# A change to a kernel

A Trainium2 kernel in raw Bass. Each change is traced through the code before it is run; then its result is given, and at the end why.

## The kernel

This version passes the check below. Parts that the changes do not touch are left out, as marked.

~~~python
import concourse.bass as bass
from concourse import mybir
from contextlib import ExitStack
def two_layer_gnn_kernel(nc, x, src, dst, type16, type32, weight0, basis, coeff, self_weight, bias, out):
    f32, i32 = mybir.dt.float32, mybir.dt.int32
    ALU, ACT, AX = mybir.AluOpType, mybir.ActivationFunctionType, mybir.AxisListType
    N, D = x.shape
    E = src.shape[0]
    R = (weight0.shape[0], coeff.shape[0])
    NB = basis.shape[0]
    P = 128
    D1 = D + 1
    TT = 50
    NP = N // TT
    assert NP * TT == N and NP <= P
    CH = 10
    NCH = TT // CH
    CP = CH // 2
    GT = 16
    GE = GT * P
    G = -(-E // GE)
# ... lines 22 to 27 stand in the diff
    HALVES = [KEYS[l] // COLS for l in range(2)]
    RC = COLS // NW
    M = [D1, D]
    MP = [D1, 2 * D]
    assert HALVES == [1, 2]
    BANKT = 4
    UNITS = GT // BANKT
    HB = 4
    SPAN = P
    MAXW = (N - 1) // NW + 1
    MAXV = (N - 1) // SPAN + 1
    VBITS = MAXV.bit_length()
    ROW = 80
    NO_EDGE = -1000000
    EPS = 1e-5
    table = [nc.dram_tensor(f"table{l}", (P * TT, D), f32, kind="Internal").ap() for l in range(2)]
    table_v = [table[l].rearrange("(p t) f -> p (t f)", p=P) for l in range(2)]
    x_v = x.rearrange("(p t) f -> p (t f)", t=TT)
    out_v = out.rearrange("(p t) f -> p (t f)", t=TT)
    ctx = ExitStack()
    with ctx:
        def sb(name, shape, dt=f32):
            return ctx.enter_context(nc.sbuf_tensor(name, shape, dt))
        def sem(name):
            return ctx.enter_context(nc.semaphore(name))
        def sems(name):
# ... lines 54 to 65 stand in the diff
        gath = sb("gath", [P, 2, GT, ROW])
        idx = sb("idx", [P, 2, GT], i32)
        onehot = sb("onehot", [P, 2, 2048])
        agg = sb("agg", [P, RC, GT, NW])
        natx = sb("natx", [P, 2048])
        keyw = sb("keyw", [P, GT])
        iotaK = [sb(f"iotaK{l}", [P, HALVES[l], RC, NW]) for l in range(2)]
        iotaS = sb("iotaS", [P, SPAN])
        slot = sb("slot", [P, G])
        slotw = sb("slotw", [P, 1])
        slotv = sb("slotv", [P, 1])
        slothot = sb("slothot", [P, SPAN])
        y = sb("y", [P, D1])
        ident = sb("ident", [P, P])
        rep = sb("rep", [GT, P])
        rowf = sb("rowf", [1, 3, P])
        rows = sb("rows", [1, 3, P], i32)
        BASE, WINS, SPANS = range(3)
        COUNTS = 1
        tmin = sb("tmin", [P, GT])
        tmax = sb("tmax", [P, GT])
        trel = sb("trel", [P, GT])
        tminT = sb("tminT", [GT, P])
        gm = sb("gm", [P, 8])
        GMIN, GMAX, GW, GV = range(4)
        gi = sb("gi", [P, 2], i32)
        gj = sb("gj", [P, 2], i32)
# ... lines 93 to 98 stand in the diff
        var = sb("var", [P, CH])
        std = sb("std", [P, CH])
        rstd = sb("rstd", [P, CH])
        sq = sb("sq", [P, CH, D])
        rdeg = sb("rdeg", [P, TT])
        nat = [onehot[0:G, 0, :], agg[0:G, :, :, :].rearrange("p r c n -> p (r c n)"), onehot[0:G, 1, :],
# ... lines 105 to 123 stand in the diff
        s_w = sem("s_w")
        s_basis = sem("s_basis")
        s_id0 = sem("s_id0")
        s_ident = sem("s_ident")
        s_rep = sem("s_rep")
        s_lane = sem("s_lane")
        s_const = sem("s_const")
        s_issue = sem("s_issue")
        s_srcf = sem("s_srcf")
        s_srcps = sem("s_srcps")
        s_srcT = sem("s_srcT")
        s_setup = sem("s_setup")
        s_keys = sem("s_keys")
        s_keyps = sem("s_keyps")
        s_keyT = sem("s_keyT")
        s_gm = sem("s_gm")
        s_tminps = sem("s_tminps")
        s_tminT = sem("s_tminT")
        s_rowps = sem("s_rowps")
        s_rows = sem("s_rows")
        s_cops = sem("s_cops")
# ... lines 145 to 153 stand in the diff
        s_keyw = sems("s_keyw")
        s_hot = sems("s_hot")
        s_tiles = sems("s_tiles")
        s_agg = sems("s_agg")
        s_yps = sems("s_yps")
        s_y = sems("s_y")
        s_slotw = sems("s_slotw")
        s_slotv = sems("s_slotv")
        s_slothot = sems("s_slothot")
        s_spanstep = sems("s_spanstep")
        s_span = sems("s_span")
# ... lines 165 to 184 stand in the diff
            def zero(self):
                self.eng.reg_mov(self.reg, 0)
            def add(self, n):
                self.eng.reg_add(self.reg, self.reg, n)
            def value(self):
                return self.eng.snap(self.reg, min_val=0, max_val=self.high)
        def group_counts(eng, g):
            both = eng.value_load(rows[0:1, COUNTS, bass.ds(g, 1)], min_val=0, max_val=MAXW << VBITS | MAXV)
            wins = eng.snap(both >> VBITS, min_val=1, max_val=MAXW)
            spans = eng.snap(both & ((1 << VBITS) - 1), min_val=1, max_val=MAXV)
            return wins, spans
# ... lines 196 to 205 stand in the diff
                sp.dma_start(t[0:96, :], arr[0:96 * GE].rearrange("(g e) -> g e", e=GE)).then_inc(s, 16)
                sp.dma_start(t[96:G - 1, :], arr[96 * GE:(G - 1) * GE].rearrange("(g e) -> g e", e=GE))\
# ... lines 208 to 229 stand in the diff
            nc.gpsimd.affine_select(out=ident[:, :], in_=ident[:, :], compare_op=ALU.not_equal, fill=1.0, base=0,
                                    pattern=[[-1, P]], channel_multiplier=1).then_inc(s_ident, 1)
            nc.gpsimd.affine_select(out=rep[:, :], in_=rep[:, :], compare_op=ALU.is_ge, fill=0.0, base=0,
                                    pattern=[[1, P]], channel_multiplier=-NW).then_inc(s_rep, 1)
            pool.wait_ge(s_rep, 1)
            nc.gpsimd.affine_select(out=rep[:, :], in_=rep[:, :], compare_op=ALU.is_ge, fill=0.0, base=NW - 1,
                                    pattern=[[-1, P]], channel_multiplier=NW).then_inc(s_rep, 1)
            nc.gpsimd.iota(lane[:, :], [[0, 1]], base=0, channel_multiplier=1).then_inc(s_lane, 1)
            for l in range(2):
                nc.gpsimd.iota(iotaK[l][:, :, :, :], [[RC, HALVES[l]], [1, RC], [R[l], NW]], base=0, channel_multiplier=0,
                               allow_small_or_imprecise_dtypes=True).then_inc(s_const, 1)
            nc.gpsimd.iota(iotaS[:, :], [[1, SPAN]], base=0, channel_multiplier=0,
# ... lines 242 to 248 stand in the diff
                            out=gath[:, b, c, 0:D], out_offset=None, in_=table[l],
                            in_offset=bass.IndirectOffsetOnAxis(ap=idx[:, b, c:c + 1], axis=0))\
                            .then_inc(s_gath[l][b], 16)
                pool.wait_ge(s_store[l], 16 * NCH)
                for b in range(2):
                    pool.wait_ge(s_idx[l], b + 1)
                    gather_group(b, GT)
                def gather_again(g, b, tiles):
                    pool.wait_ge(s_group[l], g - 1)
                    pool.wait_ge(s_idx[l], g + 1)
                    pool.sem_inc(s_issue, 1)
                    gather_group(b, tiles)
                with pool.Fori(1, G // 2 - 1) as i:
                    for b in range(2):
                        gather_again(i * 2 + b, b, GT)
                gather_again(G - 2, 0, GT)
# ... lines 265 to 326 stand in the diff
                    nc.scalar.activation(idx[:, b, :], srcT[:, bass.ds(g, 1), :].rearrange("p a c -> p (a c)"),
                                         ACT.Copy).then_inc(s_idx[l], 1)
                def aggregates(g):
                    wins, spans = group_counts(act, g)
                    with act.Fori(0, wins):
                        k = act_wins.value()
                        for u in range(UNITS):
                            if u == 0:
                                act.wait_ge(s_y[l], k + 1)
                            act.wait_ge(s_tiles[l], k * UNITS + (u + 1))
                            nc.scalar.activation(agg[0:MP[l], :, u * BANKT:(u + 1) * BANKT, :]
                                                 .rearrange("p r c n -> p c r n"),
                                                 ps[0:MP[l], u, :].rearrange("p (c r n) -> p c r n", c=BANKT, r=RC),
                                                 ACT.Copy).then_inc(s_agg[l], 1)
# ... lines 341 to 355 stand in the diff
                with act.Fori(0, G // 2 - 1) as i:
                    for b in range(2):
                        senders(i * 2 + (b + 2), b, (i + 1) * (16 * GT))
# ... lines 359 to 365 stand in the diff
            pe_spans = Count(pe, "pe_spans", MAXW * MAXV * G)
            def turn_edges(a, bank, done):
                for c in range(GT):
                    last = nc.tensor.transpose(ps_flat[:, bank * 512 + c * P:bank * 512 + c * P + G],
                                               nat[a][:, c * P:(c + 1) * P], ident[0:G, 0:G])
                last.then_inc(done, 1)
            pe.wait_ge(s_ident, 1)
            pe.wait_ge(s_srcf, 1)
            turn_edges(SRC, 0, s_srcps)
            pe.wait_ge(s_basis, 32)
            nc.tensor.transpose(ps[0:NB, 4, 0:R[1]], co[:, :], ident[0:R[1], 0:R[1]]).then_inc(s_cops, 1)
            pe.wait_ge(s_coT, 1)
            bas_v = bas.rearrange("b (i o) -> b o i", o=D)
            for o in range(D):
                for half in range(2):
                    last = nc.tensor.matmul(ps_flat[half * D:(half + 1) * D, 2048 + o * RC:2048 + (o + 1) * RC],
                                            bas_v[:, o, :], coT[:, half * RC:(half + 1) * RC], start=True, stop=True)
            last.then_inc(s_w1ps, 1)
# ... lines 384 to 439 stand in the diff
                        pe.wait_ge(s_gath[l][b], gathers)
                        k = pe_wins.value()
                        for c in range(GT):
                            u, i = divmod(c, BANKT)
                            if i == 0:
                                pe.wait_ge(s_agg[l], k * UNITS + (u + 1))
                            if c % (GT // HB) == 0:
                                pe.wait_ge(s_hot[l], k * HB + (c // (GT // HB) + 1))
                            for half in range(HALVES[l]):
                                last = nc.tensor.matmul(ps[half * D:half * D + M[l], u, i * COLS:(i + 1) * COLS],
                                                        gath[:, b, c, 0:M[l]],
                                                        hot_v[l][:, c, half * COLS:(half + 1) * COLS],
                                                        start=True, stop=True)
                            if i == BANKT - 1:
                                last.then_inc(s_tiles[l], 1)
                        pe.wait_ge(s_agg[l], k * UNITS + 2 * UNITS)
                        pe.wait_ge(s_y[l], k + 1)
                        for r in range(RC):
                            last = nc.tensor.matmul(ps_y[l], agg[0:MP[l], r, :, :].rearrange("i c n -> i (c n)"),
                                                    W[l][:, r, :], start=(r == 0), stop=(r == RC - 1))
                        last.then_inc(s_yps[l], 1)
                        with pe.Fori(0, spans):
                            a = pe_spans.value()
                            pe.wait_ge(s_y[l], k + 2)
                            pe.wait_ge(s_slothot[l], a + 1)
                            nc.tensor.matmul(ps_acc[l], y[:, 0:M[l]], slothot[:, :], start=True, stop=True)\
                                .then_inc(s_span[l], 1)
                            pe_spans.add(1)
                        pe_wins.add(1)
                    pe.wait_ge(s_span[l], pe_spans.value())
                    pe.sem_inc(s_group[l], 1)
                pe_wins.zero()
                pe_spans.zero()
                with pe.Fori(0, G // 2 - 1) as i:
                    for b in range(2):
# ... lines 475 to 487 stand in the diff
                nc.vector.memset(keyT[l][:, G:G + 1, :], -1.0).then_inc(s_keypad, 1)
            dve_wins = Count(dve, "dve_wins", MAXW * G)
# ... lines 490 to 536 stand in the diff
            setup.step(nc.vector.tensor_scalar(trel[0:G, :], tmin[0:G, :], gm[0:G, GMIN:GMIN + 1], None, ALU.subtract))
            setup.step(nc.vector.tensor_reduce(out=gi[0:G, 0:1], in_=tmax[0:G, :], axis=AX.X, op=ALU.max))
            setup.step(nc.vector.tensor_tensor(gi[0:G, 1:2], gm[0:G, GMAX:GMAX + 1], gm[0:G, GMIN:GMIN + 1],
                                               ALU.subtract))
            for j, n in enumerate((NW, SPAN)):
# ... lines 542 to 603 stand in the diff
                dve_spans.zero()
                def build_onehot():
                    HC = GT // HB
                    for i in range(HB):
                        nc.vector.tensor_tensor(
                            hot_v[l][:, i * HC:(i + 1) * HC, :],
                            iotaK[l][:, :, :, :].rearrange("p (a h) r n -> p a (h r n)", a=1)
                            .broadcast_to([P, HC, KEYS[l]]),
                            keyw[:, i * HC:(i + 1) * HC].rearrange("p (c a) -> p c a", a=1)
                            .broadcast_to([P, HC, KEYS[l]]), ALU.is_equal).then_inc(s_hot[l], 1)
# ... lines 614 to 619 stand in the diff
                    dve.wait_ge(s_slotw[l], dve_wins.value() + g + 1)
                    nc.vector.tensor_copy(slotw[:, :], slot[:, bass.ds(g, 1)]).then_inc(s_slotw[l], 1)
                    with dve.Fori(0, wins) as w:
                        k = dve_wins.value()
                        dve.wait_ge(s_slotw[l], k + g + 2)
                        dve.wait_ge(s_spanstep[l], dve_spans.value() + 1)
                        nc.vector.tensor_copy(slotv[:, :], slotw[:, :]).then_inc(s_slotv[l], 1)
                        dve.wait_ge(s_slotv[l], k + 1)
                        nc.vector.tensor_scalar(slotw[:, :], slotw[:, :], float(NW), None, ALU.add)\
                            .then_inc(s_slotw[l], 1)
                        dve.wait_ge(s_hot[l], k * HB + HB)
                        with dve.If(w + 1 < wins):
                            nc.vector.tensor_scalar(keyw[:, :], keyw[:, :], float(-KEYS[l]), None, ALU.add)\
                                .then_inc(s_keyw[l], 1)
                        with dve.Else():
                            nc.vector.tensor_copy(keyw[:, :], keyT[l][:, bass.ds(g + 1, 1), :]
# ... lines 636 to 641 left out
                        with dve.Fori(0, spans) as v:
                            a = dve_spans.value()
# ... lines 644 to 647 left out
                            nc.vector.tensor_scalar(slotv[:, :], slotv[:, :], float(-SPAN), None, ALU.add)\
                                .then_inc(s_spanstep[l], 1)
                            dve.wait_ge(s_span[l], a + 1)
                            dve.wait_ge(s_acc[l], a + 1)
                            start = nc.s_assert_within(
                                base + v * SPAN, 0, N - 1,
                                skip_runtime_bounds_check_because="it is at most the group's largest receiver")
                            win = accT[0:M[l], bass.ds(start, SPAN)]
                            nc.vector.tensor_tensor(win, win, ps_acc[l], ALU.add).then_inc(s_acc[l], 1)
                            dve_spans.add(1)
# ... lines 658 to 667 stand in the diff
_INS = ["x", "src", "dst", "edge_type_16", "edge_type_32", "L0_gnn_weight", "L1_gnn_basis", "L1_gnn_coeff",
        "L1_gnn_self_weight", "L1_gnn_bias"]
def kernel(**inputs):
    import numpy as np
    import concourse.bacc as bacc
    from concourse import mybir as mb
    from concourse.bass_utils import run_bass_kernel_spmd
    nc = bacc.Bacc("TRN2", target_bir_lowering=False, num_devices=1)
    arrays, args = {}, []
# ... lines 677 to 685 left out
~~~

## The check

Each version is built for the chip and then run in the instruction-level simulator with its race detector on. The run must end, and the outputs must be finite and agree with the reference within bounds. A version can fail by a data race, a semaphore race, a deadlock, NaN or inf, wrong values, a read of memory that it has not written, or a refusal by the build. The simulator fills memory that was never written with NaN and refuses most reads of bytes that still belong to an earlier tile. The race detector takes semaphore waits and drains, with what follows from them, as order. Queue order serves between TensorE's matmuls and transposes, except in the row-tile case below; on another engine it does not order a compute instruction's write after an earlier compute instruction's read, whatever the distance. It also counts as data races, when nothing orders them, two engines on one PSUM bank and 32-partition quadrant, reads included; two matmuls from different row tiles of one tiling mode into one bank and quadrant; and two Pool instructions in which different Q7 cores both read or both write the same 16 partitions, the cores being counted from each operand's start partition. A wait on an engine's compute instruction covers its earlier compute instructions. Most reads of SBUF or PSUM bytes last written under another tensor's name are refused, padding included.

## Change 1, to the kernel above

~~~diff
--- before.py
+++ after.py
@@ -22,6 +22,7 @@
     assert G % 2 == 0
     LASTE = E - (G - 1) * GE
     LASTT = -(-LASTE // P)
+    REST = -LASTE % P
     NW = P // GT
     KEYS = [NW * R[l] for l in range(2)]
     COLS = 128
@@ -54,12 +55,10 @@
             return [sem(f"{name}{l}") for l in range(2)]
         xs = sb("xs", [P, TT, D])
         h = sb("h", [P, TT, D])
-        hc = sb("hc", [P, CH, D])
-        hT = sb("hT", [P, CP, P])
+        hT = sb("hT", [P, TT // 2, P])
         accT = sb("accT", [D1, P * TT])
-        accC = sb("accC", [D1, CH, P])
         W = [sb("W0", [D1, R[0], D1]), sb("W1", [P, RC, D])]
-        selfW = sb("selfW", [P, D])
+        selfW = sb("selfW", [P, P])
         biasB = sb("biasB", [P, 1, D])
         srcT = sb("srcT", [P, G, GT])
         keyT = [sb(f"keyT{l}", [P, G + 1, GT]) for l in range(2)]
@@ -93,6 +92,7 @@
         lane = sb("lane", [P, 1], i32)
         lane8i = sb("lane8i", [P, 1], i32)
         lane8 = sb("lane8", [P, 1])
+        bas = sb("bas", [NB, D * D])
         coT = sb("coT", [NB, R[1]])
         co = sb("co", [R[1], NB])
         mean = sb("mean", [P, CH])
@@ -105,19 +105,22 @@
                natx[0:G, :]]
         nat_i = [t.bitcast(i32) for t in nat]
         SRC, DST, T16, T32 = range(4)
-        bas = accT[0:NB, 0:D * D]
         hot_v = [onehot[:, :, :].rearrange("p a n -> p (a n)")[:, 0:GT * KEYS[l]]
                  .rearrange("p (c k) -> p c k", c=GT) for l in range(2)]
         ps = ctx.enter_context(nc.psum_tensor("ps", [P, 8, 512], f32))
         ps_flat = ps[:, :, :].rearrange("p b n -> p (b n)")
         ps_y = [ps[:, 4, 0:M[l]] for l in range(2)]
         ps_acc = [ps[0:M[l], 5, 0:SPAN] for l in range(2)]
-        ps_hT = ps_flat[:, 6 * 512:6 * 512 + CP * P]
-        ps_out = ps[:, 0:2, 0:480].rearrange("p b (t n) -> p b t n", n=96)
-        ps_self = ps[:, 2:4, 0:CP * D]
+        ps_out = [ps[:, 2 * i:2 * i + 2, 0:480].rearrange("p b (t n) -> p b t n", n=96) for i in range(2)]
+        ps_hT = [ps_flat[:, (4 + 2 * i) * 512:(4 + 2 * i) * 512 + CP * P] for i in range(2)]
+        ps_self = ps_flat[:, 0:TT * D]
+        ps_rel = ps[0:GT, 6, 0:G]
+        ps_slot = ps[:, 6, P:P + G]
+        ps_rows = ps[0:1, 7, 0:3 * P]
+        accT_t = accT[:, :].rearrange("d (p t) -> d t p", t=TT)
         s_pad = sem("s_pad")
-        s_xzero = sem("s_xzero")
-        s_x = sem("s_x")
+        s_xzero = [sem("s_xzero_first"), sem("s_xzero_rest")]
+        s_x = [sem("s_x_first"), sem("s_x_rest")]
         s_src = sem("s_src")
         s_edges = sem("s_edges")
         s_wzero = sem("s_wzero")
@@ -145,9 +148,10 @@
         s_coT = sem("s_coT")
         s_w1ps = sem("s_w1ps")
         s_w1 = sem("s_w1")
-        s_ln, s_var, s_std, s_h = sems("s_ln"), sems("s_var"), sems("s_std"), sems("s_h")
+        s_ln, s_centered, s_sq = sems("s_ln"), sems("s_centered"), sems("s_sq")
+        s_var, s_std, s_h = sems("s_var"), sems("s_std"), sems("s_h")
         s_store = sems("s_store")
-        s_hc, s_hTps, s_hT, s_selfps, s_self = [sem(n) for n in ("s_hc", "s_hTps", "s_hT", "s_selfps", "s_self")]
+        s_hTps, s_hT, s_selfps, s_self = [sem(n) for n in ("s_hTps", "s_hT", "s_selfps", "s_self")]
         s_idx = sems("s_idx")
         s_gath = [[sem(f"s_gath{l}{b}") for b in range(2)] for l in range(2)]
         s_group = sems("s_group")
@@ -165,20 +169,20 @@
         s_acc = sems("s_acc")
         s_keypad = sem("s_keypad")
         s_rowf = sem("s_rowf")
-        s_accC, s_outps, s_outev = sems("s_accC"), sems("s_outps"), sems("s_outev")
+        s_zeroed, s_outps, s_outev = sems("s_zeroed"), sems("s_outps"), sems("s_outev")
+        s_xsum = sem("s_xsum")
         s_base = sem("s_base")
-        s_xsum = sem("s_xsum")
         s_final = sem("s_final")
         s_out = sem("s_out")
         class Chain:
-            def __init__(self, eng, s, base=0):
-                self.eng, self.s, self.base, self.n = eng, s, base, 0
+            def __init__(self, eng, s):
+                self.eng, self.s, self.n = eng, s, 0
             def step(self, ins):
                 self.n += 1
                 ins.then_inc(self.s, 1)
-                self.eng.wait_ge(self.s, self.base + self.n)
+                self.eng.wait_ge(self.s, self.n)
         def chunk(t, c):
-            return t[:, bass.ds(c * CH, CH), :]
+            return t[:, c * CH:(c + 1) * CH, :]
         class Count:
             def __init__(self, eng, name, high):
                 self.eng, self.reg, self.high = eng, eng.alloc_register(name), high
@@ -196,10 +200,12 @@
         block = ctx.enter_context(nc.Block())
         @block.sync
         def _(sp):
-            sp.dma_start(xs[0:96, :, :].rearrange("p t f -> p (t f)"), x_v[0:96, :]).then_inc(s_x, 16)
-            sp.wait_ge(s_xzero, 1)
-            for p0, p1 in ((96, 112), (112, NP)):
-                sp.dma_start(xs[p0:p1, :, :].rearrange("p t f -> p (t f)"), x_v[p0:p1, :]).then_inc(s_x, 16)
+            for i, (t0, t1) in enumerate(((0, CH), (CH, TT))):
+                for p0, p1 in ((0, 96), (96, 112), (112, NP)):
+                    if p0 == 96:
+                        sp.wait_ge(s_xzero[i], 1)
+                    sp.dma_start(xs[p0:p1, t0:t1, :].rearrange("p t f -> p (t f)"), x_v[p0:p1, t0 * D:t1 * D])\
+                      .then_inc(s_x[i], 16)
             sp.wait_ge(s_pad, 4)
             for a, arr, s in ((DST, dst, s_edges), (T16, type16, s_edges), (T32, type32, s_edges)):
                 t = nat_i[a]
@@ -208,22 +214,28 @@
                   .then_inc(s, 16)
                 sp.dma_start(t[G - 1:G, 0:LASTE], arr[(G - 1) * GE:E].rearrange("(g e) -> g e", g=1))\
                   .then_inc(s, 16)
-            sp.dma_start(nat_i[DST][G - 1:G, LASTE:GE], dst[E - (GE - LASTE):E].rearrange("(g e) -> g e", g=1))\
-              .then_inc(s_edges, 16)
+            for e0, e1 in ((LASTE, LASTE + REST), (LASTE + REST, GE)):
+                if e1 > e0:
+                    sp.dma_start(nat_i[DST][G - 1:G, e0:e1], dst[E - (e1 - e0):E].rearrange("(g e) -> g e", g=1))\
+                      .then_inc(s_edges, 16)
             for l in range(2):
-                with sp.Fori(0, NCH) as c:
+                for c in range(NCH):
                     sp.wait_ge(s_h[l], c + 1)
-                    sp.dma_start(table_v[l][:, bass.ds(c * (CH * D), CH * D)],
+                    sp.dma_start(table_v[l][:, c * (CH * D):(c + 1) * (CH * D)],
                                  chunk(h, c).rearrange("p t f -> p (t f)")).then_inc(s_store[l], 16)
-            with sp.Fori(0, NCH) as c:
+            for c in range(NCH):
                 sp.wait_ge(s_final, c + 1)
                 for p0, p1 in ((0, 112), (112, NP)):
-                    sp.dma_start(out_v[p0:p1, bass.ds(c * (CH * D), CH * D)],
-                                 h[p0:p1, bass.ds(c * CH, CH), :].rearrange("p t f -> p (t f)"))\
+                    sp.dma_start(out_v[p0:p1, c * (CH * D):(c + 1) * (CH * D)],
+                                 h[p0:p1, c * CH:(c + 1) * CH, :].rearrange("p t f -> p (t f)"))\
                       .then_inc(s_out, 16)
             sp.wait_ge(s_out, 32 * NCH)
         @block.gpsimd
         def _(pool):
+            nc.gpsimd.memset(xs[96:P, CH:TT, :], 0.0).then_inc(s_xzero[1], 1)
+            pool.wait_ge(s_xzero[1], 1)
+            nc.gpsimd.memset(W[0][:, :, :], 0.0).then_inc(s_wzero, 1)
+            nc.gpsimd.memset(selfW[:, :], 0.0).then_inc(s_wzero, 1)
             nc.gpsimd.memset(ident[:, :], 0.0).then_inc(s_id0, 1)
             nc.gpsimd.memset(rep[:, :], 1.0).then_inc(s_id0, 1)
             pool.wait_ge(s_id0, 2)
@@ -242,7 +254,12 @@
                            allow_small_or_imprecise_dtypes=True).then_inc(s_const, 1)
             nc.gpsimd.memset(gath[:, :, :, :], 1.0).then_inc(s_const, 1)
             pool.wait_ge(s_const, 4)
+            nc.gpsimd.memset(accT[:, :], 0.0).then_inc(s_zeroed[0], 1)
             for l in range(2):
+                if l == 1:
+                    for c in range(NCH):
+                        pool.wait_ge(s_outps[0], c + 1)
+                        nc.gpsimd.memset(accT_t[:, c * CH:(c + 1) * CH, :], 0.0).then_inc(s_zeroed[1], 1)
                 def gather_group(b, tiles):
                     for c in range(tiles):
                         nc.gpsimd.indirect_dma_start(
@@ -265,62 +282,44 @@
                 gather_again(G - 1, 1, LASTT)
         @block.scalar
         def _(act):
+            act.dma_start(bas[:, :], basis.rearrange("b i o -> b (i o)")).then_inc(s_basis, 16)
+            act.dma_start(co[:, :], coeff).then_inc(s_basis, 16)
             act.wait_ge(s_pad, 1)
             act.dma_start(nat_i[SRC][0:96, :], src[0:96 * GE].rearrange("(g e) -> g e", e=GE)).then_inc(s_src, 16)
             act.dma_start(nat_i[SRC][96:G - 1, :], src[96 * GE:(G - 1) * GE].rearrange("(g e) -> g e", e=GE))\
                .then_inc(s_src, 16)
             act.dma_start(nat_i[SRC][G - 1:G, 0:LASTE], src[(G - 1) * GE:E].rearrange("(g e) -> g e", g=1))\
                .then_inc(s_src, 16)
-            act.dma_start(bas, basis.rearrange("b i o -> b (i o)")).then_inc(s_basis, 16)
-            act.dma_start(co[:, :], coeff).then_inc(s_basis, 16)
-            act.wait_ge(s_wzero, 2)
+            act.wait_ge(s_wzero, 3)
             act.dma_start(W[0][0:D, :, 0:D], weight0.rearrange("r i o -> i r o")).then_inc(s_w, 16)
             for half in range(2):
-                act.dma_start(selfW[half * D:(half + 1) * D, :], self_weight).then_inc(s_w, 16)
+                part = slice(half * D, (half + 1) * D)
+                act.dma_start(selfW[part, part], self_weight).then_inc(s_w, 16)
             act.dma_start(biasB[:, 0, :], bias.rearrange("(a n) -> a n", a=1).broadcast_to([P, D]))\
                .then_inc(s_w, 16)
             act_wins = Count(act, "act_wins", MAXW * G)
             act_spans = Count(act, "act_spans", MAXW * MAXV * G)
-            def std_of(l, c):
+            def spread(l, c):
+                act.wait_ge(s_centered[l], c + 1)
+                nc.scalar.activation(sq[:, :, :], chunk(h, c), ACT.Square).then_inc(s_sq[l], 1)
                 act.wait_ge(s_var[l], c + 1)
                 nc.scalar.activation(std[:, :], var[:, :], ACT.Sqrt).then_inc(s_std[l], 1)
-            def copy_sums(l):
-                act.wait_ge(s_acc[l], act_spans.value() + 1)
-                def copy(c, first=False):
-                    if not first:
-                        act.wait_ge(s_outps[l], c)
-                    nc.scalar.activation(accC[:, :, :], accT[:, :].rearrange("d (p t) -> d t p", t=TT)
-                                         [:, bass.ds(c * CH, CH), :], ACT.Copy).then_inc(s_accC[l], 1)
-                copy(0, first=True)
-                with act.Fori(1, NCH) as c:
-                    copy(c)
-            std_of(0, 0)
+            spread(0, 0)
             act.wait_ge(s_src, 48)
             nc.scalar.activation(nat[SRC], nat_i[SRC], ACT.Copy).then_inc(s_srcf, 1)
-            with act.Fori(1, NCH) as c:
-                std_of(0, c)
+            spread(0, 1)
+            act.wait_ge(s_cops, 1)
+            nc.scalar.activation(coT[:, :], ps[0:NB, 4, 0:R[1]], ACT.Copy).then_inc(s_coT, 1)
+            spread(0, 2)
             act.wait_ge(s_srcps, 1)
             nc.scalar.activation(srcT[:, :, :], ps_flat[:, 0:GT * P].rearrange("p (c g) -> p g c", c=GT)[:, 0:G, :],
                                  ACT.Copy).then_inc(s_srcT, 1)
+            spread(0, 3)
+            spread(0, 4)
             for l in range(2):
                 if l == 1:
-                    def self_chunk(c, first=False):
-                        if not first:
-                            act.wait_ge(s_hTps, c)
-                        act.wait_ge(s_h[1], c + 1)
-                        nc.scalar.activation(hc[:, :, :], chunk(h, c), ACT.Copy).then_inc(s_hc, 1)
-                        act.wait_ge(s_hTps, c + 1)
-                        if not first:
-                            act.wait_ge(s_selfps, c)
-                        nc.scalar.activation(hT[:, :, :], ps_hT.rearrange("p (j n) -> p j n", j=CP), ACT.Copy)\
-                            .then_inc(s_hT, 1)
-                    copy_sums(0)
-                    std_of(1, 0)
-                    std_of(1, 1)
-                    self_chunk(0, first=True)
-                    with act.Fori(1, NCH - 1) as c:
-                        std_of(1, c + 1)
-                        self_chunk(c)
+                    act.wait_ge(s_gath[0][0], 16 * GT * (G // 2))
+                    act.wait_ge(s_gath[0][1], 16 * (GT * (G // 2 - 1) + LASTT))
                 def senders(g, b, gathers):
                     if gathers is not None:
                         act.wait_ge(s_gath[l][b], gathers)
@@ -341,15 +340,31 @@
                         act_wins.add(1)
                         act_spans.add(spans)
                 act.wait_ge(s_srcT, 1)
-                if l == 1:
-                    act.wait_ge(s_gath[0][0], 16 * GT * (G // 2))
-                    act.wait_ge(s_gath[0][1], 16 * (GT * (G // 2 - 1) + LASTT))
                 for b in range(2):
                     senders(b, b, None)
-                if l == 1:
-                    self_chunk(NCH - 1)
-                act.wait_ge(s_rows, 3)
-                act.wait_ge(s_keyT, 2)
+                if l == 0:
+                    act.wait_ge(s_w1ps, 1)
+                    nc.scalar.activation(W[1][:, :, :], ps_flat[:, 2048:2048 + D * RC]
+                                         .rearrange("i (o r) -> i r o", r=RC), ACT.Copy).then_inc(s_w1, 1)
+                    for k, bank in enumerate((0, 4)):
+                        act.wait_ge(s_keyps, k + 1)
+                        nc.scalar.activation(keyT[k][:, 0:G, :], ps_flat[:, bank * 512:bank * 512 + GT * P]
+                                             .rearrange("p (c g) -> p g c", c=GT)[:, 0:G, :], ACT.Copy)\
+                            .then_inc(s_keyT, 1)
+                    act.wait_ge(s_keyT, 2)
+                    act.wait_ge(s_rows, 3)
+                else:
+                    def take_hT(c):
+                        act.wait_ge(s_hTps, c + 1)
+                        nc.scalar.activation(hT[:, c * CP:(c + 1) * CP, :],
+                                             ps_hT[c % 2].rearrange("p (j n) -> p j n", j=CP), ACT.Copy)\
+                            .then_inc(s_hT, 1)
+                    for c in range(NCH):
+                        spread(1, c)
+                        if c >= 2:
+                            take_hT(c - 2)
+                    take_hT(NCH - 2)
+                    take_hT(NCH - 1)
                 act.sem_inc(s_agg[l], UNITS)
                 act_wins.zero()
                 act_spans.zero()
@@ -359,7 +374,6 @@
                         aggregates(i * 2 + b)
                 for g in range(G - 2, G):
                     aggregates(g)
-            copy_sums(1)
         @block.tensor
         def _(pe):
             pe_wins = Count(pe, "pe_wins", MAXW * G)
@@ -384,56 +398,54 @@
             pe.wait_ge(s_keys, 1)
             pe.wait_ge(s_srcT, 1)
             turn_edges(T16, 0, s_keyps)
-            pe.wait_ge(s_keys, 2)
-            pe.wait_ge(s_w1, 1)
-            turn_edges(T32, 4, s_keyps)
             pe.wait_ge(s_gm, 1)
-            pe.wait_ge(s_keyT, 1)
-            nc.tensor.transpose(ps[0:GT, 0, 0:G], trel[0:G, :], ident[0:G, 0:G]).then_inc(s_tminps, 1)
+            nc.tensor.transpose(ps_rel, trel[0:G, :], ident[0:G, 0:G]).then_inc(s_tminps, 1)
             for j, a in enumerate((GMIN, GW, GV)):
-                last = nc.tensor.matmul(ps_flat[0:1, 1024 + j * P:1024 + j * P + G], gm[0:G, a:a + 1], ident[0:G, 0:G],
+                last = nc.tensor.matmul(ps_rows[:, j * P:j * P + G], gm[0:G, a:a + 1], ident[0:G, 0:G],
                                         start=True, stop=True)
             last.then_inc(s_rowps, 1)
             pe.wait_ge(s_tminT, 1)
             pe.wait_ge(s_rep, 2)
-            nc.tensor.matmul(ps[:, 1, 0:G], rep[:, :], tminT[:, 0:G], start=True, stop=True).then_inc(s_tminps, 1)
+            nc.tensor.matmul(ps_slot, rep[:, :], tminT[:, 0:G], start=True, stop=True).then_inc(s_tminps, 1)
+            pe.wait_ge(s_keys, 2)
+            pe.wait_ge(s_w1, 1)
             pe.wait_ge(s_rows, 3)
+            turn_edges(T32, 4, s_keyps)
             pe.wait_ge(s_keyT, 2)
             pe.wait_ge(s_w, 64)
-            def turn_sums(l):
-                def turn(c, first=False):
-                    pe.wait_ge(s_accC[l], c + 1)
-                    if not first:
-                        pe.wait_ge(s_outev[l], c)
-                    for t in range(CH):
-                        last = nc.tensor.transpose(ps_out[:, t // 5, t % 5, 0:D1], accC[:, t, :], ident[0:D1, 0:D1])
-                    last.then_inc(s_outps[l], 1)
-                turn(0, first=True)
-                with pe.Fori(1, NCH) as c:
-                    turn(c)
-            def self_chunk(c, first=False):
-                pe.wait_ge(s_hc, c + 1)
+            def turn_sums(l, c):
+                if c == 0:
+                    pe.wait_ge(s_acc[l], pe_spans.value() + 1)
+                if c >= 2:
+                    pe.wait_ge(s_outev[l], c - 1)
+                for t in range(CH):
+                    last = nc.tensor.transpose(ps_out[c % 2][:, t // 5, t % 5, 0:D1], accT_t[:, c * CH + t, :],
+                                               ident[0:D1, 0:D1])
+                last.then_inc(s_outps[l], 1)
+            def turn_h(c):
+                pe.wait_ge(s_h[1], c + 1)
+                if c >= 2:
+                    pe.wait_ge(s_hT, c - 1)
                 for j in range(CP):
-                    last = nc.tensor.transpose(ps_hT[:, j * P:(j + 1) * P],
-                                               hc[:, 2 * j:2 * j + 2, :].rearrange("p t f -> p (t f)"), ident[:, :])
+                    t = c * CH + 2 * j
+                    last = nc.tensor.transpose(ps_hT[c % 2][:, j * P:(j + 1) * P],
+                                               h[:, t:t + 2, :].rearrange("p t f -> p (t f)"), ident[:, :])
                 last.then_inc(s_hTps, 1)
-                pe.wait_ge(s_hT, c + 1)
-                if not first:
-                    pe.wait_ge(s_self, c)
-                for j in range(CP):
-                    for half in range(2):
-                        part = slice(half * D, (half + 1) * D)
-                        last = nc.tensor.matmul(ps_self[:, half, j * D:(j + 1) * D], hT[part, j, :], selfW[part, :],
-                                                start=True, stop=True)
-                last.then_inc(s_selfps, 1)
             for l in range(2):
                 if l == 1:
-                    turn_sums(0)
-                    self_chunk(0, first=True)
-                    with pe.Fori(1, NCH) as c:
-                        self_chunk(c)
+                    for c in range(NCH):
+                        turn_sums(0, c)
+                        if c >= 2:
+                            turn_h(c - 2)
+                    turn_h(NCH - 2)
+                    turn_h(NCH - 1)
+                    pe.wait_ge(s_hT, NCH)
                     pe.wait_ge(s_outev[0], NCH)
-                    pe.wait_ge(s_self, NCH)
+                    for j in range(TT // 2):
+                        last = nc.tensor.matmul(ps_self[:, j * P:(j + 1) * P], hT[:, j, :], selfW[:, :],
+                                                start=True, stop=True)
+                    last.then_inc(s_selfps, 1)
+                    pe.wait_ge(s_self, 1)
                 def sum_group(g, b, gathers):
                     wins, spans = group_counts(pe, g)
                     with pe.Fori(0, wins):
@@ -475,13 +487,15 @@
                         sum_group(i * 2 + b, b, (i + 1) * (16 * GT))
                 sum_group(G - 2, 0, 16 * GT * (G // 2))
                 sum_group(G - 1, 1, 16 * (GT * (G // 2 - 1) + LASTT))
-            turn_sums(1)
+            for c in range(NCH):
+                turn_sums(1, c)
         @block.vector
         def _(dve):
-            for a in range(4):
-                nc.vector.memset(nat_i[a][96:G, LASTE:GE], NO_EDGE if a in (T16, T32) else 0).then_inc(s_pad, 1)
-            nc.vector.memset(xs[96:P, :, :], 0.0).then_inc(s_xzero, 1)
-            nc.vector.memset(W[0][:, :, :], 0.0).then_inc(s_wzero, 1)
+            for a in (SRC,):
+                nc.vector.memset(nat_i[a][96:G, LASTE:GE], 0).then_inc(s_pad, 1)
+            nc.vector.memset(xs[96:P, 0:CH, :], 0.0).then_inc(s_xzero[0], 1)
+            for a in (DST, T16, T32):
+                nc.vector.memset(nat_i[a][96:G, LASTE:GE], 0 if a == DST else NO_EDGE).then_inc(s_pad, 1)
             dve.wait_ge(s_wzero, 1)
             nc.vector.memset(W[0][D:D1, :, D:D1], 1.0).then_inc(s_wzero, 1)
             for l in range(2):
@@ -490,47 +504,54 @@
             dve_spans = Count(dve, "dve_spans", MAXW * MAXV * G)
             def wide(v):
                 return v[:, :].rearrange("p (t a) -> p t a", a=1).broadcast_to([P, CH, D])
-            def ln_stats(l, c):
-                ch = Chain(dve, s_ln[l], c * 6)
-                hh = chunk(h, c)
-                ch.step(nc.vector.tensor_reduce(out=mean[:, :], in_=chunk(xs, c), axis=AX.X, op=ALU.add))
-                ch.step(nc.vector.tensor_scalar(mean[:, :], mean[:, :], 1.0 / D, None, ALU.mult))
-                ch.step(nc.vector.tensor_tensor(hh, chunk(xs, c), wide(mean), ALU.subtract))
-                ch.step(nc.vector.tensor_tensor(sq[:, :, :], hh, hh, ALU.mult))
-                ch.step(nc.vector.tensor_reduce(out=var[:, :], in_=sq[:, :, :], axis=AX.X, op=ALU.add))
+            def center(l, c):
+                if l == 1:
+                    x4 = chunk(xs, c).rearrange("p (b t) f -> p b t f", b=2)
+                    dve.wait_ge(s_outps[0], c + 1)
+                    nc.vector.tensor_tensor(x4, x4, ps_out[c % 2][:, :, :, 0:D], ALU.add).then_inc(s_xsum, 1)
+                    nc.vector.tensor_scalar(rdeg[:, c * CH:(c + 1) * CH]
+                                            .rearrange("p (b t a) -> p b t a", b=2, a=1),
+                                            ps_out[c % 2][:, :, :, D:D1], 1.0, None, ALU.max).then_inc(s_outev[0], 1)
+                    dve.wait_ge(s_xsum, c + 1)
+                ln[l].step(nc.vector.tensor_reduce(out=mean[:, :], in_=chunk(xs, c), axis=AX.X, op=ALU.add))
+                ln[l].step(nc.vector.tensor_scalar(mean[:, :], mean[:, :], 1.0 / D, None, ALU.mult))
+                nc.vector.tensor_tensor(chunk(h, c), chunk(xs, c), wide(mean), ALU.subtract)\
+                    .then_inc(s_centered[l], 1)
+            def variance(l, c):
+                dve.wait_ge(s_sq[l], c + 1)
+                ln[l].step(nc.vector.tensor_reduce(out=var[:, :], in_=sq[:, :, :], axis=AX.X, op=ALU.add))
                 nc.vector.tensor_scalar(var[:, :], var[:, :], 1.0 / D, EPS, ALU.mult, ALU.add)\
                     .then_inc(s_var[l], 1)
-            def ln_scale(l, c):
-                ch = Chain(dve, s_ln[l], c * 6 + 5)
+            def scale(l, c):
                 dve.wait_ge(s_std[l], c + 1)
-                ch.step(nc.vector.reciprocal(rstd[:, :], std[:, :]))
+                ln[l].step(nc.vector.reciprocal(rstd[:, :], std[:, :]))
                 nc.vector.scalar_tensor_tensor(chunk(h, c), chunk(h, c), 0.0, wide(rstd), ALU.max, ALU.mult)\
                     .then_inc(s_h[l], 1)
-            dve.wait_ge(s_xzero, 1)
-            dve.wait_ge(s_x, 48)
-            ln_stats(0, 0)
-            with dve.Fori(0, NCH - 1) as c:
-                ln_scale(0, c)
-                ln_stats(0, c + 1)
-            ln_scale(0, NCH - 1)
-            dve.wait_ge(s_cops, 1)
-            nc.vector.tensor_copy(coT[:, :], ps[0:NB, 4, 0:R[1]]).then_inc(s_coT, 1)
+            ln = [Chain(dve, s_ln[l]) for l in range(2)]
+            def layernorm(l):
+                for c in range(NCH):
+                    if l == 0 and c < 2:
+                        dve.wait_ge(s_xzero[c], 1)
+                        dve.wait_ge(s_x[c], 48)
+                    center(l, c)
+                    if c > 0:
+                        scale(l, c - 1)
+                    variance(l, c)
+                scale(l, NCH - 1)
+            layernorm(0)
             def tiles(t):
                 return t.rearrange("g (c p) -> g c p", p=P)
             setup = Chain(dve, s_setup)
-            dve.wait_ge(s_edges, 16 * 10)
-            setup.step(nc.vector.tensor_copy(nat[DST], nat_i[DST]))
-            setup.step(nc.vector.tensor_reduce(out=tmin[0:G, :], in_=tiles(nat[DST]), axis=AX.X, op=ALU.min))
-            setup.step(nc.vector.tensor_reduce(out=tmax[0:G, :], in_=tiles(nat[DST]), axis=AX.X, op=ALU.max))
-            setup.step(nc.vector.tensor_tensor(tiles(nat[DST]), tiles(nat[DST]),
+            dve.wait_ge(s_edges, 16 * (9 + 1 + (REST > 0)))
+            setup.step(nc.vector.tensor_reduce(out=tmin[0:G, :], in_=tiles(nat_i[DST]), axis=AX.X, op=ALU.min))
+            setup.step(nc.vector.tensor_reduce(out=tmax[0:G, :], in_=tiles(nat_i[DST]), axis=AX.X, op=ALU.max))
+            setup.step(nc.vector.tensor_tensor(tiles(nat[DST]), tiles(nat_i[DST]),
                                                tmin[0:G, :].rearrange("g (c a) -> g c a", a=1).broadcast_to([G, GT, P]),
                                                ALU.subtract))
-            for l, a in enumerate((T16, T32)):
+            def keys(l, a):
                 nc.vector.scalar_tensor_tensor(nat[a], nat[DST], float(R[l]), nat_i[a], ALU.mult, ALU.add)\
                     .then_inc(s_keys, 1)
-            dve.wait_ge(s_w1ps, 1)
-            nc.vector.tensor_copy(W[1][:, :, :], ps_flat[:, 2048:2048 + D * RC].rearrange("i (o r) -> i r o", r=RC))\
-                .then_inc(s_w1, 1)
+            keys(0, T16)
             setup.step(nc.vector.tensor_reduce(out=gm[0:G, GMIN:GMIN + 1], in_=tmin[0:G, :], axis=AX.X, op=ALU.min))
             setup.step(nc.vector.tensor_reduce(out=gm[0:G, GMAX:GMAX + 1], in_=tmax[0:G, :], axis=AX.X, op=ALU.max))
             setup.step(nc.vector.tensor_tensor(tmax[0:G, :], tmax[0:G, :], tmin[0:G, :], ALU.subtract))
@@ -542,62 +563,31 @@
                 setup.step(nc.vector.tensor_scalar(gj[0:G, j:j + 1], gi[0:G, j:j + 1], n.bit_length() - 1, None,
                                                    ALU.arith_shift_right))
             nc.vector.tensor_scalar(gm[0:G, GW:GV + 1], gj[0:G, :], 1.0, None, ALU.add).then_inc(s_gm, 1)
+            keys(1, T32)
             dve.wait_ge(s_lane, 1)
             setup.step(nc.vector.tensor_scalar(lane8i[:, :], lane[:, :], NW - 1, None, ALU.bitwise_and))
             setup.step(nc.vector.tensor_copy(lane8[:, :], lane8i[:, :]))
-            for l, bank in enumerate((0, 4)):
-                dve.wait_ge(s_keyps, l + 1)
-                nc.vector.tensor_copy(keyT[l][:, 0:G, :], ps_flat[:, bank * 512:bank * 512 + GT * P]
-                                      .rearrange("p (c g) -> p g c", c=GT)[:, 0:G, :]).then_inc(s_keyT, 1)
             dve.wait_ge(s_tminps, 1)
-            nc.vector.tensor_copy(tminT[:, 0:G], ps[0:GT, 0, 0:G]).then_inc(s_tminT, 1)
+            nc.vector.tensor_copy(tminT[:, 0:G], ps_rel).then_inc(s_tminT, 1)
             dve.wait_ge(s_rowps, 1)
-            nc.vector.tensor_copy(rowf[:, :, 0:G], ps_flat[0:1, 1024:1024 + 3 * P]
-                                  .rearrange("p (a g) -> p a g", a=3)[:, :, 0:G]).then_inc(s_rowf, 1)
+            nc.vector.tensor_copy(rowf[:, :, 0:G], ps_rows.rearrange("p (a g) -> p a g", a=3)[:, :, 0:G])\
+                .then_inc(s_rowf, 1)
             dve.wait_ge(s_rowf, 1)
             nc.vector.tensor_copy(rows[:, BASE, 0:G], rowf[:, BASE, 0:G]).then_inc(s_rows, 1)
             nc.vector.scalar_tensor_tensor(rows[:, COUNTS, 0:G], rowf[:, WINS, 0:G], float(1 << VBITS),
                                            rowf[:, SPANS, 0:G], ALU.mult, ALU.add).then_inc(s_rows, 1)
             dve.wait_ge(s_tminps, 2)
-            nc.vector.tensor_scalar(slot[:, :], ps[:, 1, 0:G], lane8[:, :], None, ALU.add).then_inc(s_rows, 1)
+            nc.vector.tensor_scalar(slot[:, :], ps_slot, lane8[:, :], None, ALU.add).then_inc(s_rows, 1)
             for l in range(2):
                 if l == 1:
-                    with dve.Fori(0, NCH) as c:
-                        x4 = chunk(xs, c).rearrange("p (b t) f -> p b t f", b=2)
-                        dve.wait_ge(s_outps[0], c + 1)
-                        nc.vector.tensor_tensor(x4, x4, ps_out[:, :, :, 0:D], ALU.add).then_inc(s_xsum, 1)
-                        nc.vector.tensor_scalar(rdeg[:, bass.ds(c * CH, CH)]
-                                                .rearrange("p (b t a) -> p b t a", b=2, a=1),
-                                                ps_out[:, :, :, D:D1], 1.0, None, ALU.max).then_inc(s_outev[0], 1)
-                    dve.wait_ge(s_xsum, NCH)
                     dve.wait_ge(s_store[0], 16 * NCH)
-                    def add_self(c):
-                        dve.wait_ge(s_selfps, c + 1)
-                        by_half = chunk(xs, c).rearrange("p (j a) f -> p a j f", a=2)
-                        nc.vector.tensor_tensor(by_half, by_half, ps_self.rearrange("p a (j f) -> p a j f", f=D),
-                                                ALU.add).then_inc(s_self, 1)
-                    ln_stats(1, 0)
-                    with dve.Fori(0, NCH - 1) as c:
-                        ln_scale(1, c)
-                        ln_stats(1, c + 1)
-                        add_self(c)
-                    ln_scale(1, NCH - 1)
-                    add_self(NCH - 1)
-                    dve.wait_ge(s_self, NCH)
-                    dve.wait_ge(s_w, 64)
-                    nc.vector.tensor_tensor(xs[:, :, :], xs[:, :, :], biasB[:, :, :].broadcast_to([P, TT, D]), ALU.add)\
-                        .then_inc(s_base, 1)
-                    dve.wait_ge(s_outev[0], NCH)
-                    nc.vector.reciprocal(rdeg[:, :], rdeg[:, :]).then_inc(s_base, 1)
-                if l == 1:
-                    dve.wait_ge(s_accC[0], NCH)
-                nc.vector.memset(accT[:, :], 0.0).then_inc(s_acc[l], 1)
+                    layernorm(1)
                 nc.vector.memset(slotw[:, :], 0.0).then_inc(s_slotw[l], 1)
                 nc.vector.memset(slotv[:, :], 0.0).then_inc(s_spanstep[l], 1)
                 nc.vector.memset(y[:, :], 0.0).then_inc(s_y[l], 1)
                 dve.wait_ge(s_const, 4)
                 dve.wait_ge(s_rows, 3)
-                dve.wait_ge(s_keyT, 2)
+                dve.wait_ge(s_keyT, 1 + l)
                 dve.wait_ge(s_keypad, 2)
                 dve.wait_ge(s_srcT, 1)
                 dve_wins.zero()
@@ -614,6 +604,17 @@
                 nc.vector.tensor_copy(keyw[:, :], keyT[l][:, 0, :]).then_inc(s_keyw[l], 1)
                 dve.wait_ge(s_keyw[l], 1)
                 build_onehot()
+                if l == 1:
+                    dve.wait_ge(s_selfps, 1)
+                    xf = xs[:, :, :].rearrange("p t f -> p (t f)")
+                    nc.vector.tensor_tensor(xf, xf, ps_self, ALU.add).then_inc(s_self, 1)
+                    nc.vector.reciprocal(rdeg[:, :], rdeg[:, :]).then_inc(s_base, 1)
+                    dve.wait_ge(s_self, 1)
+                    dve.wait_ge(s_w, 64)
+                    nc.vector.tensor_tensor(xs[:, :, :], xs[:, :, :], biasB[:, :, :].broadcast_to([P, TT, D]), ALU.add)\
+                        .then_inc(s_base, 1)
+                dve.wait_ge(s_zeroed[l], (1, NCH)[l])
+                dve.sem_inc(s_acc[l], 1)
                 with dve.Fori(0, G) as g:
                     wins, spans = group_counts(dve, g)
                     base = dve.value_load(rows[0:1, BASE, bass.ds(g, 1)], min_val=0, max_val=N - 1)
@@ -658,10 +659,11 @@
                         dve_wins.add(1)
             dve.wait_ge(s_base, 2)
             dve.wait_ge(s_store[1], 16 * NCH)
-            with dve.Fori(0, NCH) as c:
+            for c in range(NCH):
                 dve.wait_ge(s_outps[1], c + 1)
-                nc.vector.tensor_tensor(chunk(h, c).rearrange("p (b t) f -> p b t f", b=2), ps_out[:, :, :, 0:D],
-                                        rdeg[:, bass.ds(c * CH, CH)].rearrange("p (b t a) -> p b t a", b=2, a=1)
+                nc.vector.tensor_tensor(chunk(h, c).rearrange("p (b t) f -> p b t f", b=2),
+                                        ps_out[c % 2][:, :, :, 0:D],
+                                        rdeg[:, c * CH:(c + 1) * CH].rearrange("p (b t a) -> p b t a", b=2, a=1)
                                         .broadcast_to([P, 2, 5, D]), ALU.mult).then_inc(s_outev[1], 1)
                 dve.wait_ge(s_outev[1], c + 1)
                 nc.vector.tensor_tensor(chunk(h, c), chunk(h, c), chunk(xs, c), ALU.add).then_inc(s_final, 1)
~~~

### Trace

1. Hunks in order.
   - `REST` is added.
   - `hc` and `accC` go, `hT` grows to [P,25,P], `selfW` to [P,P], and `bas` becomes its own tensor.
   - PSUM views: `ps_out` on banks 0-1 and 2-3, `ps_hT` on 4-5 and 6-7, `ps_self` over columns 0:3200, `ps_rel` and `ps_slot` in bank 6, `ps_rows` in bank 7.
   - Semaphores: `s_xzero` and `s_x` become pairs; `s_centered`, `s_sq` and `s_zeroed` are new; `s_hc` and `s_accC` go.
   - SP loads x in two parts and splits the dst padding.
   - Pool takes over the zeroing of xs, W0, selfW and accT.
   - Scalar takes Square and the `coT`, `W[1]` and `keyT` copies, and keeps hT.
   - PE reorders setup, transposes `accT_t` directly, and does 25 block-diagonal matmuls.
   - Vector runs an unrolled layer norm and seeds `s_acc` with `sem_inc`.

2. Input zeroing. Pool: `memset(xs[96:P, CH:TT, :]...)` then `pool.wait_ge(s_xzero[1], 1)`. Counted from start partition 96, Q7 cores 0-1 write partitions 96-127; the following memsets start at 0, so other cores would own those partitions. The Trainium skill says consecutive Pool instructions are no barrier between cores; the wait just quoted is that barrier. SP waits `s_xzero[i]` before rows 96 and up; each `s_x[i]` collects three DMAs, 48, and Vector waits 48 for c = 0 and c = 1. Chunks 2-4 lie in the second part.

3. `s_wzero`: Pool adds 1 for W0, then 1 for selfW; Vector waits 1 and adds one more; Scalar waits 3. Can Vector's wait be met by something other than W0's memset? Pool's increments come in order, and Vector's own follows its wait, so no. Four DMAs on `s_w` make 64, matching `s_w, 64`.

4. Edge padding. The wait is `16 * (9 + 1 + (REST > 0))`. With an E such as 200000 (E is not printed), LASTE = 1344, REST = 64, and the pieces are 1344:1408 and 1408:2048: eleven DMAs and 176 expected. The last real tile is filled with its own 64 receivers, so its minimum and maximum do not move; the type pads stay NO_EDGE. If LASTE+REST equalled GE, one DMA fewer would arrive than counted; the shapes are not printed, but LASTT has its own gather call, which suggests a partial last group.

5. `tensor_reduce` now reads `nat_i[DST]` as int32, and the subtract writes `nat[DST]` over the same bytes. Element width and address are equal, each step waits, and the bitcast keeps the tensor name. Receivers are below 2^24, so the fp32 conversion is exact.

6. Layer norm hazards on single buffers, c then c+1. `mean` is read by the centering op; the next write of `mean` follows `dve.wait_ge(s_sq[l], c + 1)`, which Scalar raises only after `s_centered`. `sq` is rewritten after `s_centered` of c+1, later than the waited reduce of c. `var` is rewritten in variance(c+1), after scale(c) waited `s_std`. `rstd` is rewritten after a waited reduce that covers the earlier use. Each write after a read has a wait between. The unrolled Chain counts straight on, with no base needed.

7. Setup on PSUM.
   - SRC fills banks 0-3, read by Scalar before T16 through `s_srcT`.
   - co goes to bank 4; PE waits `s_coT`, then W1 fills banks 4-5.
   - T16 fills 0-3 while Scalar may read 4-5: separate banks.
   - `ps_rel` is bank 6 and `ps_rows` bank 7; `ps_slot` also uses bank 6, after `s_tminT`, which is Vector's read of `ps_rel`.
   - T32 fills 4-7 after `s_w1` and `s_rows` 3, which cover Scalar's W1 read and Vector's reads of banks 6 and 7.

   The skill's rule, guarding by bank and quadrant, is met.

8. Does Vector's weaker `s_keyT, 1 + l` let it overwrite something? In layer 0 `hot_v[0]` spans 16*128 = 2048 columns, the first half of onehot, which was nat[SRC] and is finished by `s_srcT`. T16 lies in the other half; T32 is natx. agg, once DST, is written by Scalar after `s_keyT` 2, which needs `s_keys` 2. PE waits `s_keyT` 2 before summing.

9. Setup waiting cycle: Scalar's spread 1 is followed by a wait on `s_cops`, spread 2 by `s_srcps`. PE needs only `s_srcf`, `s_basis` and Scalar's `s_coT` there, none behind a later spread. Vector's norm therefore finishes, and `s_keys` follows.

10. Layer 1 cycle, traced.
    - PE does sums 0 and 1; sum 2 needs `s_outev` 1, from center(0).
    - turn_h(0) needs `s_h` 1: scale(0) in Vector's trip 1.
    - Trip 2: center(2) uses sum 2. Scalar does spread 2, then take_hT(0).
    - PE trip 4: sum 4 needs `s_outev` 3; turn_h(2) needs `s_h` 3 and `s_hT` 1, both reachable.
    - Tail: turn_h(4) needs `s_hT` 3, from take_hT(2) after spread 4.

    Every wait has an earlier producer. Bank reuse in `ps_out` and `ps_hT` trails by two chunks and is guarded by `s_outev` c-1 and `s_hT` c-1.

11. `ps_self` touches banks 0-6. PE waits `s_hT` NCH and `s_outev[0]` NCH, so all readers are done. Each of 25 outputs is 128 columns inside a bank. Column j*128 + half*64 + f is t = 2j+half, the flat order of xs; selfW's off-diagonal blocks are Pool's zeros. PE then waits `s_self` 1 before the summing banks are reused. Vector reaches that add after `build_onehot`, which needs no PE work: no cycle. The add has one PSUM input.

12. accT. Pool zeros it once, `s_zeroed[0]`. For layer 1 chunk c is zeroed after `s_outps[0]` c+1, hence after PE's strided reads and, through `s_acc`, after Vector's accumulations. Vector waits `(1, NCH)[l]`, then `dve.sem_inc(s_acc[l], 1)`. Could that sequencer increment publish unfinished work? It publishes only Pool's zeroing, already waited for. The first accumulation waits 1; PE waits spans+1, needing the last one. Pool blocks on `s_outps` before its layer 1 gathers, but PE's sums need no such gather.

13. idx reuse: Scalar first waits both `s_gath[0]` totals. gath is rewritten after `s_store[1]`, which follows `s_outps` and so PE's layer 0 matmuls. h is rewritten at center after `s_store[0]`, and at the end after `s_store[1]` and `s_outps[1]`, which follow turn_h.

14. Tail: rdeg's reciprocal follows waited norm steps; bias waits `s_self`; `s_base` reaches 2. Output c waits `s_outps[1]` c+1, and PE trails `s_outev[1]` by two.

15. Space: bas adds 16 KiB, hT 10 KiB, selfW 256 bytes, less 7.5 KiB; the printed tensors come to about 162 KiB, well under 208.

16. No fault stands. The riskiest new access is Pool's zeroing of accT beside PE's direct transposes, closed by `pool.wait_ge(s_outps[0], c + 1)` and `dve.wait_ge(s_zeroed[l], (1, NCH)[l])`. A pass is forecast, with some doubt left for the unprinted E and left-out lines.

Verdict before the run: it passes the check (chance of passing: 83 in 100).

### Result

The version passed the check.

## Why change 1 passed

A near version failed with a data race:

~~~text
RaceCondition: Serialization hazard (Pool instruction with Q7 core 0 writing SBUF partitions 96-111 then Pool instruction with Q7 core 6 writing SBUF partitions 96-111): the earlier instruction is Pool instruction #5 and engine Pool is only synchronized with Pool instructions through #4 when the current instruction issues; two Q7 cores both reading, or both writing, the same 16 SBUF partitions at the same time can corrupt data and hang the Pool engine (seen on trn2 hardware). Make the Pool engine wait for the earlier instruction's completion before it issues the current one.
Earlier instruction:
[cut]
~~~

From that version to this one:

~~~diff
--- before.py
+++ after.py
@@ -234,4 +234,5 @@
         def _(pool):
             nc.gpsimd.memset(xs[96:P, CH:TT, :], 0.0).then_inc(s_xzero[1], 1)
+            pool.wait_ge(s_xzero[1], 1)
             nc.gpsimd.memset(W[0][:, :, :], 0.0).then_inc(s_wzero, 1)
             nc.gpsimd.memset(selfW[:, :], 0.0).then_inc(s_wzero, 1)
~~~

The tightest place is the start of the Pool block, where three new memsets stand close together. `nc.gpsimd.memset(xs[96:P, CH:TT, :], 0.0)` starts at partition 96, so, with the cores counted from the start partition, Q7 core 0 writes partitions 96-111. `nc.gpsimd.memset(selfW[:, :], 0.0)` starts at 0 over all 128 partitions, so core 6 writes 96-111. The skill's GPSIMD page says consecutive Pool instructions are not a barrier between cores. The line `pool.wait_ge(s_xzero[1], 1)` supplies the order.

The near version lacked only that line. Its message names core 0 and then core 6, both writing partitions 96-111, with Pool synchronized only through #4 and the earlier instruction #5. The pair is the xs and selfW memsets: W0's memset lies between them, but W0 has D1 = 65 partitions and does not reach 96. The rule that counts two cores writing the same 16 partitions as a hazard comes from the message, and it is real on trn2.

In the kernel before this change the xs and W0 memsets ran on Vector, so no such Pool pair existed here. The accT reuse is ordered by `pool.wait_ge(s_outps[0], c + 1)` and the `s_zeroed[l]` wait.

The trace in hindsight. Step 2 decided it: it named the shifted core map and the wait.

- Step 1: "Pool takes over the zeroing of xs, W0, selfW and accT". Vector still zeroes the first chunk with `nc.vector.memset(xs[96:P, 0:CH, :], 0.0)`, and selfW was not zeroed before this change.
- Step 2: "the following memsets start at 0, so other cores would own those partitions". W0's memset covers partitions 0-64 only; selfW's is the first that reaches 96.
- Step 9: PE "needs only `s_srcf`, `s_basis` and Scalar's `s_coT` there". It also waits `s_ident`, raised by Pool, whose earlier waits are on its own memsets; no cycle follows.
- Step 15: "about 162 KiB". With step 4's sample E the printed tensors sum to about 163,000 bytes, near 159 KiB, still well under 208.

Step 4 guessed E. The result settles the DMA count for the tested E; another E is not run.

To carry over. When memory clears move to Pool, list each operand's start partition and extent. Where different Q7 cores both read or both write the same 16 partitions in two Pool instructions, near or far apart, check for a Pool wait or an explicit drain that covers the earlier one before the later issues.
